# A change to a kernel

A Trainium2 kernel in raw Bass. Each change is traced through the code before it is run; then its result is given, and at the end why.

## The inputs

From the reference program:

~~~python
kernel_name = 'mk_adj_ffn_d1_adj_256_5df999'
_drawn_inputs = setup_inputs
def setup_inputs(seed: int = 0):
    np.random.seed(seed)
    _w = jnp.asarray
    def _rec_inputs():
        import jax
        import jax.numpy as jnp
        _gk = jax.random.key(seed)
        x = -0.000929 + 1 * jax.random.normal(jax.random.fold_in(_gk, 1), (8192, 256), jnp.float32)
        _a = jax.random.bernoulli(jax.random.fold_in(_gk, 2), 0.00195312, (8192, 8192))
        _a = jnp.logical_or(_a, jnp.swapaxes(_a, -1, -2))
        _a = jnp.logical_or(_a, jnp.eye(8192, dtype=bool))
        adj = _a.astype(jnp.int32)
        return x, adj
    x, adj = _rec_inputs()
    def _L0_gnn_setup():
        import jax, jax.numpy as jnp
        import numpy as np
        N = 4096
        IN_F = 256
        OUT_F = 64
        HEADS = 4
        NEG_SLOPE = 0.2
        key = jax.random.key(seed)
        k1, k2, k3, k4 = jax.random.split(key, 4)
        x = jax.random.normal(k1, (N, IN_F), dtype=jnp.float32)
        W = jax.random.normal(k2, (HEADS, IN_F, OUT_F), dtype=jnp.float32) * (1.0 / np.sqrt(IN_F))
        a = jax.random.normal(k3, (HEADS, 2 * OUT_F), dtype=jnp.float32) * (1.0 / np.sqrt(2 * OUT_F))
        adj_matrix = jax.random.randint(k4, (N, N), 0, 2, dtype=jnp.int32)
        return {'x': x, 'W': W, 'a': a, 'adj_matrix': adj_matrix}
    _L0_gnn_all = _L0_gnn_setup()
    _L0_gnn_in = {k: v for k, v in _L0_gnn_all.items() if k in ('W', 'a', )}
    del _L0_gnn_all
    def _L0_ffn_setup():
        import jax, jax.numpy as jnp
        import numpy as np
        E = 8
        K = 2
        D = 256
        H = 512
        DOUT = 256
        EPS = 1e-05
        key = jax.random.key(seed)
        ks = jax.random.split(key, 9)
        s = 0.02
        return {'x': jax.random.normal(ks[0], (4, 8192, D), jnp.float32), 'gamma': 1.0 + 0.05 * jax.random.normal(ks[1], (D,), jnp.float32), 'beta': 0.05 * jax.random.normal(ks[2], (D,), jnp.float32), 'Wr': 0.01 * jax.random.normal(ks[3], (D, E), jnp.float32), 'br': jnp.zeros((E,), jnp.float32), 'W1': s * jax.random.normal(ks[4], (E, D, H), jnp.float32), 'b1': s * jax.random.normal(ks[5], (E, H), jnp.float32), 'W2': s * jax.random.normal(ks[6], (E, H, DOUT), jnp.float32), 'b2': s * jax.random.normal(ks[7], (E, DOUT), jnp.float32)}
    _L0_ffn_all = _L0_ffn_setup()
    _L0_ffn_in = {k: v for k, v in _L0_ffn_all.items() if k in ('gamma', 'beta', 'Wr', 'br', 'W1', 'b1', 'W2', 'b2', )}
    del _L0_ffn_all
    return {
        "x": x,
        "adj": adj,
        "L0_gnn_W": _L0_gnn_in["W"],
        "L0_gnn_a": _L0_gnn_in["a"],
        "L0_ffn_gamma": _L0_ffn_in["gamma"],
        "L0_ffn_beta": _L0_ffn_in["beta"],
        "L0_ffn_Wr": _L0_ffn_in["Wr"],
        "L0_ffn_br": _L0_ffn_in["br"],
        "L0_ffn_W1": _L0_ffn_in["W1"],
        "L0_ffn_b1": _L0_ffn_in["b1"],
        "L0_ffn_W2": _L0_ffn_in["W2"],
        "L0_ffn_b2": _L0_ffn_in["b2"],
    }
def setup_inputs(seed=0):
    import zlib
    import numpy as np
    out = dict(_drawn_inputs(seed))
    spreads = {'L0_ffn_br': (0.0, 0.1)}
    factors = {'L0_ffn_gamma': 5.943, 'L0_ffn_beta': 5.066, 'L0_ffn_b1': 8.0, 'L0_ffn_b2': 4.321}
    for name, (base, spread) in spreads.items():
        noise = np.random.default_rng([zlib.crc32(name.encode()), seed]).standard_normal(out[name].shape)
        drawn = base * np.exp(spread * noise) if base else spread * noise
        out[name] = jnp.asarray(drawn.astype(out[name].dtype))
    for name, factor in factors.items():
        out[name] = (out[name] * factor).astype(out[name].dtype)
    return out
~~~

## The kernel

This version passes the check below. Parts that the changes do not touch are left out, as marked.

~~~python
from contextlib import ExitStack
import concourse.bass as bass
from concourse import mybir
F32 = mybir.dt.float32
F32R = mybir.dt.float32r
BF16 = mybir.dt.bfloat16
F16 = mybir.dt.float16
U32 = mybir.dt.uint32
ALU = mybir.AluOpType
ACT = mybir.ActivationFunctionType
AX = mybir.AxisListType.X
ABSMAX = bass.bass_isa.ReduceOp.absmax
RMAX = bass.bass_isa.ReduceOp.max
P = 128
SLOPE = 0.2
LN_EPS = 1e-5
SHARP = 2.0 ** 60
HALF_TOP = 2.0 ** 14
TILES = 4
CH = TILES * P
def make_identity(nc, pool, ident, written):
    nc.gpsimd.memset(ident[:, :], 0.0).then_inc(written, 1)
    pool.wait_ge(written, 1)
    nc.gpsimd.affine_select(out=ident[:, :], in_=ident[:, :], compare_op=ALU.not_equal, fill=1.0,
                            base=0, pattern=[[-1, P]], channel_multiplier=1).then_inc(written, 1)
def past(c, n):
    return not isinstance(c, int) or c >= n
def turns(eng, chunks, ring, step):
    for slot in range(ring):
        step(0, slot)
    with eng.Fori(1, chunks // ring) as i:
        for slot in range(ring):
            step(i, slot)
def project(nc, x, gnn_w, gnn_a, xt_dram, s_dram, keep):
    N, D = x.shape
    H, _, O = gnn_w.shape
    NT, NC, KD = N // P, N // CH, D // P
    RING = 4
    W1 = H * O + 2 * H
    cE, cF, dsharp, ndst, E, F = (keep[name] for name in ("cE", "cF", "dsharp", "ndst", "E", "F"))
    with ExitStack() as ctx:
        def sb(name, shape, dt=F32):
            return ctx.enter_context(nc.sbuf_tensor(name, shape, dt))
        def ps(name, shape, dt=F32):
            return ctx.enter_context(nc.psum_tensor(name, shape, dt))
        def sem(name):
            return ctx.enter_context(nc.semaphore(name))
# ... lines 48 to 104 left out
        def _(pool):
            make_identity(nc, pool, ident, s_id)
            nc.gpsimd.memset(eps[:, :], LN_EPS).then_inc(s_const, 1)
            pool.wait_ge(s_top, H + 1)
            nc.gpsimd.partition_all_reduce(gtop[:, :], top[:, :], P, RMAX).then_inc(s_gtop, 1)
        @block.sync
        def _(sp):
            sp.dma_start(xin[0][:, :, :], x_v[0]).then_inc(s_x[0], 16)
            for k in range(KD):
                sp.dma_start(wext[:, k, 0:H * O].rearrange("p (h o) -> p h o", h=H),
                             gnn_w[:, k * P:(k + 1) * P, :].rearrange("h p o -> p h o")).then_inc(s_w, 16)
            sp.dma_start(arow[:, :, :, :].rearrange("p h s o -> p (h s o)"),
                         gnn_a.rearrange("(u h) f -> u (h f)", u=1).broadcast_to([P, H * 2 * O])
                         ).then_inc(s_a, 16)
            for c in range(1, RING):
                sp.dma_start(xin[c][:, :, :], x_v[c]).then_inc(s_x[c], 16)
            with sp.Fori(0, NC // RING - 1) as i:
                for slot in range(RING):
                    sp.wait_ge(s_xn, RING * i + slot + 1)
                    sp.dma_start(xin[slot][:, :, :], x_v[RING * (i + 1) + slot]).then_inc(s_x[slot], 16)
            sp.wait_ge(s_srow, 1)
            sp.dma_start(s_dram.rearrange("h (t p) -> t h p", p=P), srow[:, :, :]).then_inc(s_sst, 16)
            sp.wait_ge(s_sst, 16)
        @block.vector
        def _(dve):
# ... lines 130 to 202 left out
            dve.wait_ge(s_f, 6)
            nc.vector.tensor_scalar(alpha[:, :], vinv[:, :], HALF_TOP, None, ALU.mult).then_inc(s_f, 1)
            nc.vector.tensor_tensor(m[:, :, :], z[:, :, :], z5[:, :, :], ALU.max).then_inc(s_f, 1)
            dve.wait_ge(s_f, 8)
            nc.vector.tensor_tensor(z[:, :, :], z[:, :, :], m[:, :, :], ALU.subtract).then_inc(s_f, 1)
            nc.vector.tensor_tensor(z5[:, :, :], z5[:, :, :], m[:, :, :], ALU.subtract).then_inc(s_f, 1)
            dve.wait_ge(s_act, 2)
            nc.vector.tensor_scalar(E[:, :, :], E[:, :, :], alpha[:, 0:1], None, ALU.mult).then_inc(s_f, 1)
            nc.vector.tensor_scalar(F[:, :, :], F[:, :, :], alpha[:, 0:1], None, ALU.mult).then_inc(s_f, 1)
        @block.scalar
        def _(act):
            act.wait_ge(s_const, 1)
            def root(c, slot):
                act.wait_ge(s_aggr, c + 1)
                if past(c, 2):
                    act.wait_ge(s_rstd, c - 1)
                nc.scalar.activation(std[slot % 2][:, :], meanvar[slot % 2][:, :, 1], ACT.Sqrt,
                                     bias=eps[:, 0:1]).then_inc(s_std, 1)
            def turned(c, slot):
                act.wait_ge(s_xps, c + 1)
                nc.scalar.activation(xnT[slot % 2][:, :, :], psX[slot % 2][:, :, :], ACT.Copy).then_inc(s_xT, 1)
            def projected(c, slot, turn2):
                k = slot % 2
                act.wait_ge(s_pp, c + 1)
                if past(c, 2):
                    act.wait_ge(s_xtst[k], 16 * turn2)
                    act.wait_ge(s_sd, c - 1)
                nc.scalar.activation(xto[k][:, :, :], psP[:, :, 0:W1], ACT.Copy).then_inc(s_xto, 1)
                act.wait_ge(s_xto, c + 1)
                act.dma_start(xt_v[c], xto[k][:, :, 0:H * O]).then_inc(s_xtst[k], 16)
            def step(i, slot):
                c = RING * i + slot
                root(c, slot)
                if past(c, 1):
                    turned(c - 1, (slot - 1) % RING)
                if past(c, 2):
                    projected(c - 2, (slot - 2) % RING, RING // 2 * i + slot // 2 - 1)
            turns(act, NC, RING, step)
            turned(NC - 1, RING - 1)
            projected(NC - 2, RING - 2, NC // 2 - 1)
            projected(NC - 1, RING - 1, NC // 2 - 1)
            act.wait_ge(s_f, 1)
            nc.scalar.activation(E[:, :, :], dE[:, :, :], ACT.Exp).then_inc(s_act, 1)
            nc.scalar.activation(F[:, :, :], dE[:, :, :], ACT.Exp, scale=SLOPE).then_inc(s_act, 1)
            act.wait_ge(s_f, 10)
            nc.scalar.activation(cE[:, :, :], z[:, :, :], ACT.Exp).then_inc(s_act, 1)
            nc.scalar.activation(cF[:, :, :], z5[:, :, :], ACT.Exp).then_inc(s_act, 1)
            for slot in range(2):
                act.wait_ge(s_xtst[slot], 16 * (NC // 2))
        @block.tensor
        def _(pe):
            pe.wait_ge(s_id, 2)
            pe.wait_ge(s_fold, 3 * KD)
            def turn(c, slot):
                k = slot % 2
                pe.wait_ge(s_xn, c + 1)
                if past(c, 2):
                    pe.wait_ge(s_xT, c - 1)
                for t in range(TILES):
                    for kd in range(KD):
                        last = nc.tensor.transpose(psX[k][:, kd, t * P:(t + 1) * P],
                                                   xn[k][:, t, kd * P:(kd + 1) * P], ident[:, :])
                last.then_inc(s_xps, 1)
            def products(c, slot):
                pe.wait_ge(s_xT, c + 1)
                if past(c, 1):
                    pe.wait_ge(s_xto, c)
                for t in range(TILES):
                    for kd in range(KD):
                        last = nc.tensor.matmul(psP[:, t, 0:W1], xnT[slot % 2][:, kd, t * P:(t + 1) * P],
                                                wext[:, kd, :], start=(kd == 0), stop=(kd == KD - 1))
                last.then_inc(s_pp, 1)
            def step(i, slot):
                c = RING * i + slot
                turn(c, slot)
                if past(c, 1):
                    products(c - 1, (slot - 1) % RING)
            turns(pe, NC, RING, step)
            products(NC - 1, RING - 1)
            pe.wait_ge(s_sd, NC)
            for h in range(H):
                last = nc.tensor.transpose(psX[0][0:NT, 0, h * P:(h + 1) * P], srcdst[:, :, h], ident[:, :])
            last.then_inc(s_st, 1)
def split_rows(nc, xt_dram, V, keep, N, H, O):
    NT, NC = N // P, N // CH
    E, F = keep["E"], keep["F"]
    with ExitStack() as ctx:
        def sb(name, shape, dt=F32):
            return ctx.enter_context(nc.sbuf_tensor(name, shape, dt))
        def sem(name):
            return ctx.enter_context(nc.semaphore(name))
        RING = 4
# ... lines 295 to 303 left out
        block = ctx.enter_context(nc.Block())
        def tile_rows(c, term):
            return V[:, bass.ds(c * TILES, TILES), term, :, 0:O]
        def multiply(eng, ops, f, c, slot, turn):
# ... lines 308 to 311 left out
            ops.tensor_tensor(prod[f][slot % 2][:, :, :, :], xt[slot][:, :, :, :], fb,
                              ALU.mult).then_inc(s_prod[f], 1)
        @block.sync
        def _(sp):
            def load(c, slot):
                sp.dma_start(xt[slot][:, :, :, :].rearrange("p t h o -> p t (h o)"),
                             xt_v[c]).then_inc(s_xt[slot], 16)
            for c in range(RING):
                load(c, c)
            with sp.Fori(0, NC // RING - 1) as i:
                for slot in range(RING):
                    c = RING * i + slot
                    sp.wait_ge(s_prod[0], c + 1)
                    sp.wait_ge(s_prod[1], c + 1)
                    load(c + RING, slot)
        @block.gpsimd
        def _(pool):
            turns(pool, NC, RING, lambda i, slot: multiply(pool, nc.gpsimd, 1, RING * i + slot, slot, i))
        @block.scalar
        def _(act):
            for f, fac in enumerate((E, F)):
                last = nc.scalar.activation(V[:, :, 2 * f, :, O], fac[:, :, :], ACT.Copy)
            last.then_inc(s_one, 1)
            def step(i, slot):
                c = RING * i + slot
                for f in range(2):
                    act.wait_ge(s_prod[f], c + 1)
                    nc.scalar.activation(tile_rows(c, 2 * f), prod[f][slot % 2][:, :, :, :],
                                         ACT.Copy).then_inc(s_hi[f], 1)
            turns(act, NC, RING, step)
        @block.vector
        def _(dve):
            dve.wait_ge(s_one, 1)
            for f, fac in enumerate((E, F)):
                nc.vector.tensor_tensor(V[:, :, 2 * f + 1, :, O], fac[:, :, :], V[:, :, 2 * f, :, O],
                                        ALU.subtract).then_inc(s_onelo, 1)
            def low(c, slot, f):
                dve.wait_ge(s_hi[f], c + 1)
                nc.vector.tensor_tensor(tile_rows(c, 2 * f + 1), prod[f][slot % 2][:, :, :, :],
                                        tile_rows(c, 2 * f), ALU.subtract).then_inc(s_lo[f], 1)
            def step(i, slot):
                c = RING * i + slot
                multiply(dve, nc.vector, 0, c, slot, i)
                if past(c, 1):
                    for f in range(2):
                        low(c - 1, (slot - 1) % RING, f)
            turns(dve, NC, RING, step)
            for f in range(2):
                low(NC - 1, RING - 1, f)
def attend(nc, x, adj, s_dram, x1_dram, V, keep, H, O):
    N, D = x.shape
    NT, NC = N // P, N // CH
    PAIRS = NT // 2
    COLS = 4 * P
    LOADS = N // COLS
    PPL = COLS // P // 2
    O1 = O + 1
    EXPLICIT = 3
    IMPLICIT = H - EXPLICIT
    TH = TILES * H
    PER = 512 // O1
    NG = 2 * TH + TILES * IMPLICIT
    NB = -(-NG // PER)
    NBA = NB // 2
    GROUPS = ((0, 1), (2, 3))
    SHARE = 8
    STEPS = 6
    cE, cF, dsharp, ndst = (keep[name] for name in ("cE", "cF", "dsharp", "ndst"))
    with ExitStack() as ctx:
        def sb(name, shape, dt=F32):
            return ctx.enter_context(nc.sbuf_tensor(name, shape, dt))
        def sem(name):
            return ctx.enter_context(nc.semaphore(name))
        ident = sb("g_ident", [P, P], BF16)
        araw = [sb(f"g_araw{k}", [P, TILES, COLS], BF16) for k in range(2)]
        src = [sb(f"g_src{h}", [P, CH]) for h in range(H)]
        step = sb("g_step", [P, H, 2, CH], F16)
        A = [sb(f"g_A{k}", [P, 2, CH], F16) for k in range(4)]
        B = [sb(f"g_B{k}", [P, H, 2, CH], F16) for k in range(2)]
        C = [sb(f"g_C{k}", [P, EXPLICIT, 2, CH], F16) for k in range(2)]
        sums = sb("g_sums", [P, NG, O1])
        den = sb("g_den", [P, 2, TH])
        rden = sb("g_rden", [P, TH])
        xrow = sb("g_xrow", [P, TH, O])
        acc = ctx.enter_context(nc.psum_tensor("g_acc", [P, NB, 512], F32))
        turned = [ctx.enter_context(nc.psum_tensor(f"g_turned{k}", [P, 2, CH], BF16)) for k in range(2)]
        s_id = sem("g_identity")
        s_adj = [sem("g_adj_loaded0"), sem("g_adj_loaded1")]
        s_src = [sem(f"g_src{h}_loaded") for h in range(H)]
        s_turn = sem("g_turned_pairs")
        s_A = sem("g_A_ready")
        s_step = sem("g_step_ready")
        s_B = sem("g_B_ready")
        s_masks = sem("g_masks_ready")
        s_used = sem("g_masks_used")
        s_sumA = sem("g_sums_by_act")
        s_sumD = sem("g_sums_by_dve")
        s_den = sem("g_den_steps")
# ... lines 410 to 416 left out
        xrow_v = xrow[:, :, :].rearrange("p (t h) o -> p t (h o)", t=TILES)
        def slot_of(g):
            return acc[:, g // PER, O1 * (g % PER):O1 * (g % PER) + O1]
        def compared_by_dve(p):
            return p % SHARE == SHARE // 2
        def evacuate(copy, banks, done):
            for b in banks:
                n = min(PER, NG - b * PER)
                last = copy(sums[:, b * PER:b * PER + n, :].rearrange("p g o -> p (g o)"), acc[:, b, 0:n * O1])
            last.then_inc(done, 1)
        block = ctx.enter_context(nc.Block())
        @block.sync
        def _(sp):
            def load_src(c, h):
                rows = s_dram[h:h + 1, bass.ds(c * CH, CH)].broadcast_to([P, CH])
                sp.dma_start(src[h][:, :], rows).then_inc(s_src[h], 16)
            def chunk(c, last):
                sp.dma_start(xrow_v, x_v[c]).then_inc(s_x, 16)
                if not last:
                    for h in range(H):
                        sp.wait_ge(s_step, len(GROUPS) * (PAIRS * (c + 1) - 1) + h // 2 + 1)
                        load_src(c + 1, h)
                sp.wait_ge(s_post, STEPS * (c + 2))
                sp.dma_start(x1_v[c], xrow_v).then_inc(s_out, 16)
                sp.wait_ge(s_out, 16 * c + 16)
                sp.sem_inc(s_carry, 1)
            for h in range(H):
                load_src(0, h)
            with sp.Fori(0, NC - 1) as c:
                chunk(c, False)
            chunk(NC - 1, True)
        @block.gpsimd
        def _(pool):
            def load(c, l):
                pool.dma_start(araw[l % 2][:, :, :], adj_v[c, l]).then_inc(s_adj[l % 2], 16)
            def reload(c, l):
                pool.wait_ge(s_turn, PAIRS * c + PPL * (l + 1))
                if l + 2 < LOADS:
                    load(c, l + 2)
                else:
                    load(c + 1, l + 2 - LOADS)
            def bc(ap, n):
                return ap.unsqueeze(2).broadcast_to([P, n, O])
            def post(c, k):
                Es, Fs = sums[:, 0:TH, 0:O], sums[:, TH:2 * TH, 0:O]
                at = bass.ds(c * TILES, TILES)
                tt = nc.gpsimd.tensor_tensor
                if k == 0:
                    pool.wait_ge(s_sumA, c + 2)
                    pool.wait_ge(s_sumD, c + 2)
                    pool.wait_ge(s_den, 4 * c + 4)
                    f = sums[:, TH:2 * TH, 0:O].rearrange("p (t h) o -> p t h o", t=TILES)[:, :, EXPLICIT:H, :]
                    af = sums[:, 2 * TH:NG, 0:O].rearrange("p (t h) o -> p t h o", t=TILES)
                    tt(f, af, f, ALU.subtract).then_inc(s_post, 1)
                elif k == 1:
                    tt(Es, Es, bc(cE[:, at, :].rearrange("p t h -> p (t h)"), TH), ALU.mult).then_inc(s_post, 1)
                elif k == 2:
                    pool.wait_ge(s_post, STEPS * (c + 1) + 1)
                    tt(Fs, Fs, bc(cF[:, at, :].rearrange("p t h -> p (t h)"), TH), ALU.mult).then_inc(s_post, 1)
                elif k == 3:
                    pool.wait_ge(s_post, STEPS * (c + 1) + 3)
                    tt(Es, Es, Fs, ALU.add).then_inc(s_post, 1)
                elif k == 4:
                    pool.wait_ge(s_post, STEPS * (c + 1) + 4)
                    tt(Es, Es, bc(rden[:, :], TH), ALU.mult).then_inc(s_post, 1)
                else:
                    pool.wait_ge(s_post, STEPS * (c + 1) + 5)
                    pool.wait_ge(s_x, 16 * c + 16)
                    tt(xrow[:, :, :], xrow[:, :, :], Es, ALU.add).then_inc(s_post, 1)
            def finish(c, reload_too):
                for l in range(4):
                    if reload_too:
                        reload(c + 1, l)
                    for k in {1: (0, 1), 2: (2, 3), 3: (4, 5)}.get(l, ()):
                        post(c, k)
            pool.sem_inc(s_post, STEPS)
            make_identity(nc, pool, ident, s_id)
            load(0, 0)
            load(0, 1)
            for l in range(4):
                reload(0, l)
            with pool.Fori(0, NC - 1) as c:
                for l in range(4, LOADS):
                    reload(c, l)
                finish(c, True)
            for l in range(4, LOADS - 2):
                reload(NC - 1, l)
            finish(NC - 1, False)
        @block.scalar
        def _(act):
            def pair(c, p):
                q = PAIRS * c + p
                for g, heads in enumerate(GROUPS):
                    if past(q, 1):
                        act.wait_ge(s_B, len(GROUPS) * (q - 1) + g + 1)
                    for h in heads:
                        if p == 0:
                            act.wait_ge(s_src[h], 16 * c + 16)
                        if h == H - 1 and compared_by_dve(p):
                            continue
                        for jj in range(2):
                            last = nc.scalar.activation(step[:, h, jj, :], src[h][:, :], ACT.Sigmoid,
                                                        bias=dsharp[:, 2 * p + jj, h:h + 1], scale=SHARP)
                    last.then_inc(s_step, 1)
            def sums_out(c):
                act.wait_ge(s_used, PAIRS * (c + 1))
                act.wait_ge(s_post, STEPS * (c + 1))
                evacuate(lambda o, i: nc.scalar.activation(o, i, ACT.Copy), range(NBA), s_sumA)
            act.sem_inc(s_sumA, 1)
            pair(0, 0)
            with act.Fori(0, NC - 1) as c:
                for p in range(1, PAIRS):
                    pair(c, p)
                pair(c + 1, 0)
                sums_out(c)
            for p in range(1, PAIRS):
                pair(NC - 1, p)
            sums_out(NC - 1)
        @block.vector
        def _(dve):
            def make_A(c, p):
                q = PAIRS * c + p
                dve.wait_ge(s_turn, q + 1)
                nc.vector.tensor_scalar(A[p % 4][:, :, :], turned[p % 2][:, :, :], 0.0, None,
                                        ALU.is_gt).then_inc(s_A, 1)
            def pair(c, p, next_A):
                q = PAIRS * c + p
                k = p % 2
                def times(heads):
                    n = len(heads)
                    return A[p % 4][:, :, :].unsqueeze(1).broadcast_to([P, n, 2, CH])
                def both(group, made):
                    if H - 1 in group and compared_by_dve(p):
                        for jj in range(2):
                            nc.vector.scalar_tensor_tensor(out=B[k][:, H - 1, jj, :], in0=src[H - 1][:, :],
                                                           scalar=ndst[:, 2 * p + jj:2 * p + jj + 1],
                                                           in1=A[p % 4][:, jj, :], op0=ALU.is_gt, op1=ALU.mult)
                        group = group[:-1]
                    dve.wait_ge(s_step, made)
                    at = slice(group[0], group[-1] + 1)
                    nc.vector.tensor_tensor(B[k][:, at, :, :], step[:, at, :, :], times(group),
                                            ALU.mult).then_inc(s_B, 1)
                def other(group, made):
                    group = [h for h in group if h < EXPLICIT]
                    dve.wait_ge(s_B, made)
                    at = slice(group[0], group[-1] + 1)
                    nc.vector.tensor_tensor(C[k][:, at, :, :], times(group), B[k][:, at, :, :],
                                            ALU.subtract).then_inc(s_masks, 1)
                dve.wait_ge(s_A, q + 1)
                if past(q, 2):
                    dve.wait_ge(s_used, q - 1)
                both(GROUPS[0], 2 * q + 1)
                next_A()
                both(GROUPS[1], 2 * q + 2)
                other(GROUPS[0], 2 * q + 1)
                other(GROUPS[1], 2 * q + 2)
            def sums_out(c):
                dve.wait_ge(s_used, PAIRS * (c + 1))
                dve.wait_ge(s_post, STEPS * (c + 1))
                evacuate(lambda o, i: nc.vector.tensor_copy(o, i), range(NBA, NB), s_sumD)
                dve.wait_ge(s_sumD, c + 2)
                dve.wait_ge(s_sumA, c + 2)
                at = bass.ds(c * TILES, TILES)
                four = "p (t h) -> p t h"
                Ed, Fd = sums[:, 0:TH, O], sums[:, TH:2 * TH, O]
                fd = Fd.rearrange(four, t=TILES)[:, :, EXPLICIT:H]
                af = sums[:, 2 * TH:NG, O].rearrange(four, t=TILES)
                d0 = den[:, 0, :].rearrange(four, t=TILES)
                d1 = den[:, 1, :].rearrange(four, t=TILES)
                nc.vector.tensor_tensor(fd, af, fd, ALU.subtract)
                nc.vector.tensor_tensor(d0, Ed.rearrange(four, t=TILES), cE[:, at, :], ALU.mult).then_inc(s_den, 1)
                dve.wait_ge(s_den, 4 * c + 1)
                nc.vector.tensor_tensor(d1, Fd.rearrange(four, t=TILES), cF[:, at, :], ALU.mult).then_inc(s_den, 1)
                dve.wait_ge(s_den, 4 * c + 2)
                nc.vector.tensor_tensor(den[:, 0, :], den[:, 0, :], den[:, 1, :], ALU.add).then_inc(s_den, 1)
                dve.wait_ge(s_den, 4 * c + 3)
                nc.vector.reciprocal(rden[:, :], den[:, 0, :]).then_inc(s_den, 1)
            dve.sem_inc(s_sumD, 1)
            def nothing():
                pass
            def A_after(c, p):
                return lambda: make_A(c, p + 1) if p + 1 < PAIRS else make_A(c + 1, 0)
            make_A(0, 0)
            pair(0, 0, A_after(0, 0))
            with dve.Fori(0, NC - 1) as c:
                for p in range(1, PAIRS):
                    pair(c, p, A_after(c, p))
                pair(c + 1, 0, A_after(c + 1, 0))
                sums_out(c)
            for p in range(1, PAIRS - 1):
                pair(NC - 1, p, A_after(NC - 1, p))
            pair(NC - 1, PAIRS - 1, nothing)
            sums_out(NC - 1)
        @block.tensor
        def _(pe):
            def turn(c, p):
                k = p % 2
                if p % PPL == 0:
                    l = p // PPL
                    pe.wait_ge(s_adj[l % 2], 16 * (LOADS // 2 * c + l // 2 + 1))
                q = PAIRS * c + p
                if past(q, 2):
                    pe.wait_ge(s_A, q - 1)
                for jj in range(2):
                    col = (2 * (p % PPL) + jj) * P
                    for t in range(TILES):
                        last = nc.tensor.transpose(turned[k][:, jj, t * P:(t + 1) * P],
                                                   araw[p // PPL % 2][:, t, col:col + P], ident[:, :])
                last.then_inc(s_turn, 1)
            def products(c, p, open_banks):
                k = p % 2
                pe.wait_ge(s_masks, len(GROUPS) * (PAIRS * c + p + 1))
                if p == 0:
                    pe.wait_ge(s_sumA, c + 1)
                    pe.wait_ge(s_sumD, c + 1)
                for jj in range(2):
                    jb = 2 * p + jj
                    for t in range(TILES):
                        def add(mask, term, h, g):
                            for part in range(2):
                                opens = jb == 0 and part == 0 and g // PER not in open_banks
                                x = nc.tensor.matmul(slot_of(g), mask[:, t * P:(t + 1) * P],
                                                     V[:, jb, 2 * term + part, h, :], start=opens,
                                                     stop=(jb == NT - 1 and part == 1), skip_group_check=True)
                                if opens:
                                    open_banks.add(g // PER)
                            return x
                        for h in range(H):
                            g = t * H + h
                            last = add(B[k][:, h, jj, :], 0, h, g)
                            if h < EXPLICIT:
                                last = add(C[k][:, h, jj, :], 1, h, TH + g)
                            else:
                                last = add(B[k][:, h, jj, :], 1, h, TH + g)
                        for h in range(EXPLICIT, H):
                            last = add(A[p % 4][:, jj, :], 1, h, 2 * TH + t * IMPLICIT + h - EXPLICIT)
                last.then_inc(s_used, 1)
            pe.wait_ge(s_id, 2)
            turn(0, 0)
            turn(0, 1)
            with pe.Fori(0, NC - 1) as c:
                open_banks = set()
                for p in range(PAIRS):
                    turn(c, p + 2) if p + 2 < PAIRS else turn(c + 1, p + 2 - PAIRS)
                    products(c, p, open_banks)
            open_banks = set()
            for p in range(PAIRS):
                if p + 2 < PAIRS:
                    turn(NC - 1, p + 2)
                products(NC - 1, p, open_banks)
def mixture(nc, x1_dram, gamma, beta, wr, br, w1, b1, w2, b2, out):
    N, D = x1_dram.shape
    NE, _, HID = w1.shape
    DO = w2.shape[2]
    NC, KD, M = N // CH, D // P, HID // P
    NT_C = NE * M
    RING = 4
    AHEAD = 2
    WRING = 4
    ROWS = NE * M + 2 * KD
    with ExitStack() as ctx:
        def sb(name, shape, dt=F32):
            return ctx.enter_context(nc.sbuf_tensor(name, shape, dt))
        def sem(name):
            return ctx.enter_context(nc.semaphore(name))
# ... lines 682 to 717 left out
        psH = [ctx.enter_context(nc.psum_tensor(f"f_psH{k}", [P, CH], F32)) for k in range(AHEAD)]
        psY = [ctx.enter_context(nc.psum_tensor(f"f_psY{k}", [P, TILES, DO], F32)) for k in range(2)]
        psM = ctx.enter_context(nc.psum_tensor("f_psM", [P, CH], F32))
# ... lines 721 to 767 left out
        def flat(w, e):
            return w[:, e, :, :].rearrange("p k n -> p (k n)")
# ... lines 770 to 776 left out
        def _(sp):
            sp.dma_start(rows[0:NE * M, :], b1.rearrange("e (m p) -> (e m) p", p=P)).then_inc(s_row, 16)
            sp.dma_start(rows[NE * M:NE * M + KD, :], gamma.rearrange("(k p) -> k p", p=P)).then_inc(s_row, 16)
            sp.dma_start(rows[NE * M + KD:ROWS, :], beta.rearrange("(k p) -> k p", p=P)).then_inc(s_row, 16)
            sp.dma_start(xs[0][:, :, :], x1_v[0]).then_inc(s_x[0], 16)
            sp.dma_start(wrs[:, :, :], wr.rearrange("(k p) e -> p k e", p=P)).then_inc(s_small, 16)
            sp.dma_start(brow[:, :], br.rearrange("(u e) -> u e", u=1).broadcast_to([P, NE])).then_inc(s_small, 16)
            sp.dma_start(b2s[:, :], b2).then_inc(s_small, 16)
            for u in range(2 * NE):
                e, k = u // 2, u % 2
                if u >= WRING:
                    sp.wait_ge(s_wlo, u - WRING + 1)
                sp.dma_start(wraw[u % WRING].rearrange("p (k n) -> p k n", k=(KD, M)[k]),
                             (w1, w2)[k][e].rearrange("(k p) n -> p k n", p=P)).then_inc(s_wload[u % WRING], 16)
                if u == 1:
                    sp.dma_start(xs[1][:, :, :], x1_v[1]).then_inc(s_x[1], 16)
            def store(c, slot):
                sp.wait_ge(s_acc, NE * c + NE)
                sp.dma_start(out_v[c], xs[slot][:, :, :]).then_inc(s_st[slot], 16)
            with sp.Fori(0, NC // 2 - 1) as i:
                for slot in range(2):
                    store(2 * i + slot, slot)
                    sp.wait_ge(s_st[slot], 16 * i + 16)
                    sp.dma_start(xs[slot][:, :, :], x1_v[2 * i + slot + 2]).then_inc(s_x[slot], 16)
            store(NC - 2, 0)
            store(NC - 1, 1)
            for slot in range(2):
                sp.wait_ge(s_st[slot], 16 * (NC // 2))
        @block.gpsimd
        def _(pool):
            make_identity(nc, pool, ident, s_id)
            nc.gpsimd.memset(eps[:, :], LN_EPS).then_inc(s_const, 1)
            nc.gpsimd.iota(iota[:, :], pattern=[[1, NE]], base=0, channel_multiplier=0,
                           allow_small_or_imprecise_dtypes=True).then_inc(s_const, 1)
            for u in range(2 * NE):
                if u >= NE:
                    pool.wait_ge(s_wload[u % WRING], 16 * (u // WRING) + 16)
                    nc.gpsimd.tensor_copy(flat((w1h, w2h)[u % 2], u // 2), wraw[u % WRING][:, :]).then_inc(s_whi, 1)
                pool.wait_ge(s_whi, u + 1)
                nc.gpsimd.tensor_tensor(flat((w1l, w2l)[u % 2], u // 2), wraw[u % WRING][:, :],
                                        flat((w1h, w2h)[u % 2], u // 2).bitcast(F32),
                                        ALU.subtract).then_inc(s_wlo, 1)
        @block.scalar
        def _(act):
            def root(c, slot, aggr, done):
                act.wait_ge(aggr, c + 1)
                nc.scalar.activation(std[:, :], meanvar[:, :, 1], ACT.Sqrt, bias=eps[:, 0:1]).then_inc(done, 1)
            def turned(c, slot, k):
                g = NE * M + k
                act.wait_ge(s_tps, KD * c + k + 1)
                nc.scalar.activation(xT[:, k, :], psM[:, :], ACT.Identity, bias=cols[:, g + KD:g + KD + 1],
                                     scale=cols[:, g:g + 1]).then_inc(s_xT, 1)
            def exp_gap(c, slot):
                act.wait_ge(s_gap, c + 1)
                nc.scalar.activation(egap[:, :], gap[:, :], ACT.Exp).then_inc(s_egap, 1)
            def gates_turned(c, slot):
                act.wait_ge(s_gtps, c + 1)
                nc.scalar.activation(gatesT[:, :], psM[0:NE, :], ACT.Copy).then_inc(s_gt, 1)
            def prepare(n, i, slot):
                c = 2 * i + slot
                if n == 8:
                    root(c, slot, s_aggr1, s_std1)
                elif n == 11:
                    root(c, slot, s_aggr2, s_std2)
                elif n == 16:
                    turned(c, slot, 0)
                elif n == 18:
                    turned(c, slot, 1)
                elif n == 22:
                    exp_gap(c, slot)
                elif n == 26:
                    gates_turned(c, slot)
            def body(i, slot, last):
                c = 2 * i + slot
                for n in range(NT_C):
                    act.wait_ge(s_h, NT_C * c + n + 1)
                    nc.scalar.activation(hid[n % RING][:, :], psH[n % AHEAD][:, :], ACT.Gelu,
                                         bias=cols[:, n:n + 1]).then_inc(s_gelu, 1)
                    if not last:
                        prepare(n, i + slot, 1 - slot)
            def high(u):
                act.wait_ge(s_wload[u % WRING], 16 * (u // WRING) + 16)
                nc.scalar.activation(flat((w1h, w2h)[u % 2], u // 2), wraw[u % WRING][:, :],
                                     ACT.Copy).then_inc(s_whi, 1)
            act.wait_ge(s_const, 2)
            act.wait_ge(s_cols, 1)
            before = {10: (0, 1), 15: (2, 3), 17: (4,), 21: (5, 6), 25: (7,)}
            for n in range(NT_C):
                for u in before.get(n, ()):
                    high(u)
                prepare(n, 0, 0)
            loop(act, body)
# ... lines 869 to 889 left out
            def norm1(c, slot, part):
                norm(c, xs[slot], nrm, s_stats1, s_aggr1, s_std1, s_rstd1, s_nrm1, part)
            def norm2(c, slot, part):
                norm(c, nrm, nrm, s_stats2, s_aggr2, s_std2, s_rstd2, s_nrm2, part)
            def split_xT(c, slot):
                dve.wait_ge(s_xT, KD * (c + 1))
                nc.vector.tensor_copy(xTh[slot][:, :, :], xT[:, :, :]).then_inc(s_xh, 1)
                dve.wait_ge(s_xh, c + 1)
                tt(xTl[slot][:, :, :], xT[:, :, :], xTh[slot][:, :, :].bitcast(F32), ALU.subtract).then_inc(s_xl, 1)
# ... lines 899 to 930 left out
            def add_b2(c, slot, half):
                dve.wait_ge(s_b2ps, 2 * c + half + 1)
                two = xs[slot][:, 2 * half:2 * half + 2, :]
                tt(two, two, psM[:, :].rearrange("p (t d) -> p t d", t=2), ALU.add).then_inc(s_b2, 1)
# ... lines 935 to 996 left out
            def turn(c, slot, k):
                pe.wait_ge(s_nrm2, c + 1)
                if k:
                    pe.wait_ge(s_xT, KD * c + k)
                for t in range(TILES):
                    last = nc.tensor.transpose(psM[:, t * P:(t + 1) * P], nrm[:, t, k * P:(k + 1) * P], ident[:, :])
                last.then_inc(s_tps, 1)
# ... lines 1004 to 1010 left out
            def turn_gates(c, slot):
                pe.wait_ge(s_gates, c + 1)
                for t in range(TILES):
                    last = nc.tensor.transpose(psM[0:NE, t * P:(t + 1) * P], gates[slot][:, t, :], ident[:, :])
                last.then_inc(s_gtps, 1)
# ... lines 1016 to 1084 left out
def layer(nc, x, adj, gnn_w, gnn_a, gamma, beta, wr, br, w1, b1, w2, b2, out, only_gnn=False):
    N, D = x.shape
    H, _, O = gnn_w.shape
    NT = N // P
    xt_dram = nc.dram_tensor("xt_scratch", [N, H * O], F32, kind="Internal").ap()
    s_dram = nc.dram_tensor("src_scratch", [H, N], F32, kind="Internal").ap()
    x1_dram = out if only_gnn else nc.dram_tensor("x1_scratch", [N, D], F32, kind="Internal").ap()
    with ExitStack() as graph:
        def sb(name, shape, dt=F32):
            return graph.enter_context(nc.sbuf_tensor(name, shape, dt))
        V = sb("V", [P, NT, 4, H, O + 1], F16)
        keep = {name: sb(name, [P, NT, H]) for name in ("cE", "cF", "dsharp")}
        keep["ndst"] = sb("ndst", [P, NT])
        with ExitStack() as rows:
            for name in ("E", "F"):
                keep[name] = rows.enter_context(nc.sbuf_tensor(name, [P, NT, H], F32))
# ... lines 1101 to 1105 left out
_INS = ["x", "adj", "L0_gnn_W", "L0_gnn_a", "L0_ffn_gamma", "L0_ffn_beta", "L0_ffn_Wr", "L0_ffn_br",
        "L0_ffn_W1", "L0_ffn_b1", "L0_ffn_W2", "L0_ffn_b2"]
def kernel(**inputs):
# ... lines 1109 to 1114 left out
    for name in _INS:
        a = _np.ascontiguousarray(inputs[name])
        arrays[f"in_{name}"] = a
        args.append(nc.dram_tensor(f"in_{name}", a.shape, _mybir.dt.from_np(a.dtype), kind="ExternalInput").ap())
    out = nc.dram_tensor("out", inputs["x"].shape, _mybir.dt.float32, kind="ExternalOutput").ap()
# ... lines 1120 to 1123 left out
~~~

## The check

Each version is built for the chip and then run in the instruction-level simulator with its race detector on. The run must end, and the outputs must be finite and agree with the reference within bounds. A version can fail by a data race, a semaphore race, a deadlock, NaN or inf, wrong values, a read of memory that it has not written, or a refusal by the build. The simulator fills memory that was never written with NaN and refuses most reads of bytes that still belong to an earlier tile.

## Change 1, to the kernel above

~~~diff
--- before.py
+++ after.py
@@ -374,7 +374,7 @@
     NB = -(-NG // PER)
     NBA = NB // 2
     GROUPS = ((0, 1), (2, 3))
-    SHARE = 8
+    SHARE = 4
     STEPS = 6
     cE, cF, dsharp, ndst = (keep[name] for name in ("cE", "cF", "dsharp", "ndst"))
     with ExitStack() as ctx:
@@ -512,14 +512,12 @@
                     for h in heads:
                         if p == 0:
                             act.wait_ge(s_src[h], 16 * c + 16)
-                        if h == H - 1 and compared_by_dve(p):
-                            continue
-                        for jj in range(2):
+                        for jj in range(1 if h == H - 1 and compared_by_dve(p) else 2):
                             last = nc.scalar.activation(step[:, h, jj, :], src[h][:, :], ACT.Sigmoid,
                                                         bias=dsharp[:, 2 * p + jj, h:h + 1], scale=SHARP)
                     last.then_inc(s_step, 1)
             def sums_out(c):
-                act.wait_ge(s_used, PAIRS * (c + 1))
+                act.wait_ge(s_used, len(GROUPS) * PAIRS * (c + 1))
                 act.wait_ge(s_post, STEPS * (c + 1))
                 evacuate(lambda o, i: nc.scalar.activation(o, i, ACT.Copy), range(NBA), s_sumA)
             act.sem_inc(s_sumA, 1)
@@ -546,13 +544,16 @@
                     n = len(heads)
                     return A[p % 4][:, :, :].unsqueeze(1).broadcast_to([P, n, 2, CH])
                 def both(group, made):
-                    if H - 1 in group and compared_by_dve(p):
-                        for jj in range(2):
-                            nc.vector.scalar_tensor_tensor(out=B[k][:, H - 1, jj, :], in0=src[H - 1][:, :],
-                                                           scalar=ndst[:, 2 * p + jj:2 * p + jj + 1],
-                                                           in1=A[p % 4][:, jj, :], op0=ALU.is_gt, op1=ALU.mult)
+                    shared = H - 1 in group and compared_by_dve(p)
+                    if shared:
+                        nc.vector.scalar_tensor_tensor(out=B[k][:, H - 1, 1, :], in0=src[H - 1][:, :],
+                                                       scalar=ndst[:, 2 * p + 1:2 * p + 2],
+                                                       in1=A[p % 4][:, 1, :], op0=ALU.is_gt, op1=ALU.mult)
+                    dve.wait_ge(s_step, made)
+                    if shared:
+                        nc.vector.tensor_tensor(B[k][:, H - 1, 0, :], step[:, H - 1, 0, :], A[p % 4][:, 0, :],
+                                                ALU.mult)
                         group = group[:-1]
-                    dve.wait_ge(s_step, made)
                     at = slice(group[0], group[-1] + 1)
                     nc.vector.tensor_tensor(B[k][:, at, :, :], step[:, at, :, :], times(group),
                                             ALU.mult).then_inc(s_B, 1)
@@ -564,14 +565,16 @@
                                             ALU.subtract).then_inc(s_masks, 1)
                 dve.wait_ge(s_A, q + 1)
                 if past(q, 2):
-                    dve.wait_ge(s_used, q - 1)
+                    dve.wait_ge(s_used, 2 * q - 3)
                 both(GROUPS[0], 2 * q + 1)
                 next_A()
+                if past(q, 2):
+                    dve.wait_ge(s_used, 2 * q - 2)
                 both(GROUPS[1], 2 * q + 2)
                 other(GROUPS[0], 2 * q + 1)
                 other(GROUPS[1], 2 * q + 2)
             def sums_out(c):
-                dve.wait_ge(s_used, PAIRS * (c + 1))
+                dve.wait_ge(s_used, len(GROUPS) * PAIRS * (c + 1))
                 dve.wait_ge(s_post, STEPS * (c + 1))
                 evacuate(lambda o, i: nc.vector.tensor_copy(o, i), range(NBA, NB), s_sumD)
                 dve.wait_ge(s_sumD, c + 2)
@@ -614,9 +617,6 @@
                 if p % PPL == 0:
                     l = p // PPL
                     pe.wait_ge(s_adj[l % 2], 16 * (LOADS // 2 * c + l // 2 + 1))
-                q = PAIRS * c + p
-                if past(q, 2):
-                    pe.wait_ge(s_A, q - 1)
                 for jj in range(2):
                     col = (2 * (p % PPL) + jj) * P
                     for t in range(TILES):
@@ -625,32 +625,34 @@
                 last.then_inc(s_turn, 1)
             def products(c, p, open_banks):
                 k = p % 2
-                pe.wait_ge(s_masks, len(GROUPS) * (PAIRS * c + p + 1))
-                if p == 0:
-                    pe.wait_ge(s_sumA, c + 1)
-                    pe.wait_ge(s_sumD, c + 1)
-                for jj in range(2):
-                    jb = 2 * p + jj
-                    for t in range(TILES):
-                        def add(mask, term, h, g):
-                            for part in range(2):
-                                opens = jb == 0 and part == 0 and g // PER not in open_banks
-                                x = nc.tensor.matmul(slot_of(g), mask[:, t * P:(t + 1) * P],
-                                                     V[:, jb, 2 * term + part, h, :], start=opens,
-                                                     stop=(jb == NT - 1 and part == 1), skip_group_check=True)
-                                if opens:
-                                    open_banks.add(g // PER)
-                            return x
-                        for h in range(H):
-                            g = t * H + h
-                            last = add(B[k][:, h, jj, :], 0, h, g)
-                            if h < EXPLICIT:
-                                last = add(C[k][:, h, jj, :], 1, h, TH + g)
-                            else:
-                                last = add(B[k][:, h, jj, :], 1, h, TH + g)
-                        for h in range(EXPLICIT, H):
-                            last = add(A[p % 4][:, jj, :], 1, h, 2 * TH + t * IMPLICIT + h - EXPLICIT)
-                last.then_inc(s_used, 1)
+                for n, group in enumerate(GROUPS):
+                    pe.wait_ge(s_masks, len(GROUPS) * (PAIRS * c + p) + n + 1)
+                    if p == 0 and n == 0:
+                        pe.wait_ge(s_sumA, c + 1)
+                        pe.wait_ge(s_sumD, c + 1)
+                    for jj in range(2):
+                        for t in range(TILES):
+                            last = group_products(group, k, A[p % 4], jj, t, 2 * p + jj, open_banks)
+                    last.then_inc(s_used, 1)
+            def group_products(group, k, a, jj, t, jb, open_banks):
+                def add(mask, term, h, g):
+                    for part in range(2):
+                        opens = jb == 0 and part == 0 and g // PER not in open_banks
+                        x = nc.tensor.matmul(slot_of(g), mask[:, t * P:(t + 1) * P],
+                                             V[:, jb, 2 * term + part, h, :], start=opens,
+                                             stop=(jb == NT - 1 and part == 1), skip_group_check=True)
+                        if opens:
+                            open_banks.add(g // PER)
+                    return x
+                for h in group:
+                    g = t * H + h
+                    add(B[k][:, h, jj, :], 0, h, g)
+                    if h < EXPLICIT:
+                        last = add(C[k][:, h, jj, :], 1, h, TH + g)
+                    else:
+                        add(B[k][:, h, jj, :], 1, h, TH + g)
+                        last = add(a[:, jj, :], 1, h, 2 * TH + t * IMPLICIT + h - EXPLICIT)
+                return last
             pe.wait_ge(s_id, 2)
             turn(0, 0)
             turn(0, 1)
~~~

### Trace

1. Hunks in order.
 - `SHARE = 8` becomes 4: `compared_by_dve(p)` is true at p % 4 == 2.
 - ACT `pair`: for the shared head 3, jj = 0 is now written to `step[:, 3, 0, :]`; before, nothing was.
 - ACT `sums_out`: `s_used` target doubles.
 - DVE `both`: one `scalar_tensor_tensor` for jj = 1, one `tensor_tensor` for jj = 0 on `B[k][:, 3]`; the `s_step` wait moves.
 - DVE `pair`: `s_used` waits become `2 * q - 3`, and `2 * q - 2` after `next_A()`.
 - DVE `sums_out`: target doubles.
 - PE `turn`: the wait `pe.wait_ge(s_A, q - 1)` goes. It guarded PSUM `turned[k]`.
 - PE `products`: split by head group, two `s_masks` waits and two `s_used` increments per pair; `group_products` holds the matmuls on `acc`.

2. Constants. N = 8192, NT = 64, PAIRS = 32, CH = 512, NC = 16, COLS = 512, LOADS = 16, PPL = 2. O1 = 65, PER = 7, TH = 16, NG = 36, NB = 6. `acc` takes six banks and each `turned` [128, 2, 512] BF16 takes 2 KiB, one bank: eight banks, unchanged.

3. SHARE and ACT. Does each `s_step` increment still have a writer behind it? At p = 2, group (2, 3) writes head 2 twice, then head 3 with jj = 0; `last` is that activation. Overwriting `step[:, 3, 0]` at pair q follows `s_B >= 2(q-1)+2`, raised by the group 1 product issued after the new `tensor_tensor` that reads it. The Trainium skill states that ACT and DVE queues are strict FIFO, and the kernel throughout puts one increment on the last of several instructions. Closed.

4. `src[3]` is read by DVE ahead of its `s_step` wait at p = 2, 6, ..., 30. Is it loaded? DVE passed `s_step` of p = 0 group 1, whose ACT instruction waited for `s_src[3]`. Is it overwritten too soon? SP waits for the p = 31 group 1 `s_step`; that ACT group waited for `s_B` of p = 30 group 1, which follows the DVE read. Closed by `act.wait_ge(s_B, len(GROUPS) * (q - 1) + g + 1)`.

5. New DVE operands: step F16, A F16 and B F16 in SBUF, all [128, 512], starting at partition 0. The form matches the existing product. Legal.

6. `s_used` arithmetic. Pair r leaves the count at 2r+1 after group 0 and 2r+2 after group 1. Before B heads 0 and 1 of pair q are rewritten, pair q-2 group 0 must be over: 2(q-2)+1 = 2q-3, as written. For heads 2 and 3: 2q-2, as written, and placed before `both(GROUPS[1], ...)`. C[k] is rewritten after both waits. `make_A(q+1)` reuses A[(q+1)%4] from pair q-3, read on PE in its group 1, count 2q-4, below the 2q-3 already waited. Closed in steady state.

7. First trips: pair(0, 0) has the integer q = 0, no wait. In the Fori, c is a register, so `past` is true; at c = 0, p = 1, the target is 2·1 - 3 = -1, where the earlier form gave 0. Whether a register wait on -1 is taken as met is not settled by the printed lines; the Trainium skill does not say. It stays a possible extra fault on DVE, after `make_A(0, 1)`, which pair(0, 0) issues.

8. `sums_out` targets: 2·32·(c+1) = 64(c+1) is exactly the count after chunk c. PE cannot pass it early, since `products(c+1, 0)` waits for `s_sumA` and `s_sumD` before its first matmul. Closed.

9. Bank opening under the new matmul order. At jb = 0, group 0 covers g = 4t, 4t+1 and 16 + those: banks 0 (g 0), 1 (8), 2 (16), 3 (21), 4 (28) open there. Bank 5 holds only g = 35, head 3 with t = 3, opened in group 1 at jb = 0. Group 0 then runs jb = 1 before group 1 runs jb = 0; do bits survive? The skill's PSUM page says a start clears the bank's bits and later writes overwrite clear elements and add to set ones. Group 1 sends no second start to banks 0 to 4, so its first writes overwrite and group 0 sums stay. Closed by `g // PER not in open_banks`.

10. Masks for the PE. Group 0 waits 2q+1, raised by `other(GROUPS[0], ...)`, issued after both `both` calls. Group 1 waits 2q+2. A is complete before the DVE reads it. Closed.

11. The removed wait. `turn` for pair q writes `turned[q % 2]`, last read by `make_A(q-2)`, so `s_A >= q-1` was the exact guard. What replaces it? The loop issues `turn(c, p + 2)` before `products(c, p, open_banks)`, so turn(q) follows products(q-3), which waits for s_masks = 2(q-3)+2. DVE pair q-3 issues `make_A(q-2)` through `next_A()` before its two `other` calls, so that count covers the read. For q = 3: products(0) waits s_masks = 2, after make_A(1). For q = 32 (c = 0, p = 30): products(29) covers make_A(30). For the last, q = 511: products(508) covers make_A(509). These all hold.

12. The exception is q = 2. PE runs `turn(0, 0)`, `turn(0, 1)`, then in the loop at c = 0, p = 0 it runs turn(c, 2) before any `products`. There is no products(-1). The waits up to there are `s_id >= 2`, `s_adj[0] >= 16` and, for p = 2 with l = 1, `s_adj[1] >= 16`.

13. Does `s_adj[1]` order it indirectly? Pool issues `load(0, 0)` and `load(0, 1)` straight after the identity, with no wait on DVE. So 16 on `s_adj[1]` says nothing of `make_A(0, 0)`. That instruction waits `s_turn >= 1` and reads `turned[0]`, 1024 elements per partition, while PE is free to run turn(0, 1) and then write `turned[0]` again in turn(0, 2). No DVE signal stands before that write: a write after read on one PSUM bank, unordered. At c >= 1, p = 0 the previous chunk's products supply the cover; only this one trip lacks it.

14. The PSUM page warns that a TensorE write and a VectorE access to one bank and quadrant at once is a collision, and that a bank needs a semaphore guard. Here the former guard, `s_A >= 1` at q = 2, is gone. DMA lateness of load 1 may separate the two in time but is not an ordering.

15. Weighing: masks, used counts, bank opening and evacuation close. The -1 target in step 7 is uncertain. The unordered pair `turned[0]` in turn(0, 2) against `make_A(0, 0)` exists on every schedule and lies at the start of `attend`. The forecast is a data race reported there.

Verdict before the run: it fails with a data race (chance of passing: 7 in 100).

### Result

The version failed with a data race.

~~~text
PsumBankConflict: PSUM bank conflict (core 0): PE WRITE(g_turned0) and the earlier DVE READ(g_turned0) both use PSUM bank 6, partitions 0-31, and nothing orders them: the earlier instruction is DVE instruction #316 and engine PE is only synchronized with DVE instructions through #315.
Prior Instruction I-2451 : DVE TensorScalarPtr wait:S[g_turned_pairs]>=1 out=[dt.float16@g_A0_set:[[1024, 128], [1, 1024]]] in=[dt.bfloat16@g_turned0_set:[[1024, 128], [1, 1024]], 0] op0=AluOpType.is_gt reverse0=False op1=AluOpType.bypass reverse1=False apply_transpose=False is_tensor_scalar_addr=False is_scalar_tensor_tensor=False is_tensor_tensor_scan=False negate_second_output=False  update:S[g_A_ready]++1
Current Instruction I-3797 :  PE Matmult wait:S[g_adj_loaded1]>=R[PE_tmp_3794] out=[dt.bfloat16@g_turned0_set:[[1024, 128], [1, 128]]] in=[dt.bfloat16@g_ident_set:[[128, 128], [1, 128]], dt.bfloat16@g_araw1_set:[[2048, 128], [1, 128]]] start_tensor_calc=True stop_tensor_calc=True is_transpose=True tile_size=(128, 128) tile_position=(0, 0) 
~~~

## Trying a fix

Step 13 found it: I-2451 is `make_A(0, 0)`, DVE #316, reading `g_turned0` in bank 6, and I-3797 is a PE transpose of `turn(0, 2)`. Only that first trip lacks cover, so one wait on `s_A` ahead of the PE loop suffices.

~~~diff
--- before.py
+++ after.py
@@ -657,4 +657,5 @@
             turn(0, 0)
             turn(0, 1)
+            pe.wait_ge(s_A, 1)
             with pe.Fori(0, NC - 1) as c:
                 open_banks = set()
~~~

`s_A >= 1` means that `make_A(0, 0)` has finished reading. It needs only `turn(0, 0)`, already issued, so no deadlock follows. Every later turn of pair q is behind `products` of q - 3, whose `s_masks` count covers the read by `make_A` of q - 2. The remaining risk is the `s_used` target of -1 at q = 1 on DVE: if a register wait reads it as unsigned, DVE stalls. That lowers the chance somewhat. Chance of passing: 82 in 100.

The patched version stopped with an error in the simulator.

~~~text
ValueError: sem-ge-reg wait on semaphore #154 (g_masks_used) compares with register DVE_tmp_2477 = -1, which the hardware reads as unsigned 4294967295. A wait value must be between 0 and 2147483647.
~~~

### A second try, on top of the first

The bank conflict on `g_turned0` is gone, and a second fault of the change that it hid now shows. Semaphore #154, `g_masks_used`, is `s_used`, and DVE waits on it for `2 * q - 3`. In the first trip of the DVE Fori, c = 0 and p = 1 give q = 1; c is a register, so `past(q, 2)` is true and the target is -1. The old `q - 1` gave 0 there. Every other pair has q >= 2 and a target of at least 1, and `2 * q - 2` is never negative. The repair has to keep the p = 1 target at 0 or more in every chunk. `2 * q - 2` does: it is 64c, which `sums_out` of the previous chunk has already waited for, so nothing is held longer.

~~~diff
--- before.py
+++ after.py
@@ -566,5 +566,5 @@
                 dve.wait_ge(s_A, q + 1)
                 if past(q, 2):
-                    dve.wait_ge(s_used, 2 * q - 3)
+                    dve.wait_ge(s_used, 2 * q - 2 if p == 1 else 2 * q - 3)
                 both(GROUPS[0], 2 * q + 1)
                 next_A()
~~~

The target at p = 1 becomes 0 for c = 0 and 64c later, which is exactly the count after the previous chunk, so it can be met and still covers `B`, `C` and `A`. All other pairs keep the earlier, split wait. The `turned` guard stays. No other printed wait of the change goes negative. What remains is a fault beyond the first trip, in the split order of `products` or the accumulation, which the trace found closed. Chance of passing: 89 in 100.

The patched version passed the check.

The run confirms both patches together, not on a chip. They cure both faults: `make_A(0, 0)` is ordered before the third turn, and no target is negative. The later turns stay without the removed wait, and the split stays. At p = 1 the group 0 wait also asks for group 1 of pair q - 2, an order that `sums_out` already gives for c >= 1. "Every other pair has q >= 2" is false: `pair(0, 0)` has q = 0 and skips the wait.

## Why change 1 failed

A wait may be dropped only if the waits, explicit drains and queue order that remain still order the same pair of accesses in each trip, the first included. The Trainium skill's PSUM page asks for a semaphore guard per bank and quadrant. Before the change, `pe.wait_ge(s_A, q - 1)` gave it, with 1 at q = 2. On a chip the lost order could do harm: that page says that a TensorE write and a VectorE read on one bank and quadrant at the same time raise an error and can return wrong data.

The second fault has its own rule, from the message of the first try: a wait value must lie between 0 and 2147483647, and a register holding -1 is read as unsigned. A count that high never comes, so DVE could not go on. `past` gives no protection here, because it answers true for any register, including one that makes q = 1. Before the change the target `q - 1` was at its lowest 0 in that loop.

The trace in hindsight. The forecast was right. Steps 12 and 13 decided it, and they hold: at q = 2 there is no earlier `products`, and `s_adj[1]` is fed by a Pool load that waits for nothing on DVE. Bank 6 also fits step 2's count of six `acc` banks ahead of `turned`. Step 7 raised the target of -1 at c = 0, p = 1 but left it open. The run of the first try settled it: it is a fault of its own, which the data race had hidden. The patched version keeps that target at 0.

To carry over. When a wait is removed because later work in a software-pipelined loop implies it, check the first trips, where the iteration that would supply the cover does not exist. Here one reuse of a two-slot PSUM buffer had lost its only order. Check the rewritten wait targets there too: one that was 0 can become negative.
